# A change to a kernel

A Trainium2 kernel in raw Bass. Each change is traced through the code before it is run; then its result is given, and at the end why.

## The inputs

From the reference program:

~~~python
kernel_name = 'mk_flamingo_gated_d2_seqx_r8_758f5d'
~~~

The reference program's inputs, by name, type and shape:

~~~text
x: float32 [8, 128, 256]
ctx_2048: float32 [8, 128, 256]
g_xattn: float32 [2]
g_ffn: float32 [2]
L0_xattn_Wq: float32 [256, 256]
L0_xattn_Wk: float32 [256, 256]
L0_xattn_Wv: float32 [256, 256]
L0_ffn_gate_w: float32 [8, 256]
L0_ffn_W: float32 [256, 256]
L0_ffn_atoms: float32 [64, 2048]
L0_ffn_expert_atom_weights: float32 [8, 64]
L0_ffn_importance: float32 [8, 2048]
L0_ffn_mask_idx: int32 [2048]
L1_xattn_context_lens: int32 [1]
L1_xattn_Wq: float32 [256, 256]
L1_xattn_bq: float32 [256]
L1_xattn_gq: float32 [256]
L1_xattn_Wk: float32 [256, 256]
L1_xattn_bk: float32 [256]
L1_xattn_gk: float32 [256]
L1_xattn_Wv: float32 [256, 256]
L1_xattn_bv: float32 [256]
L1_xattn_Wk_img: float32 [256, 256]
L1_xattn_bk_img: float32 [256]
L1_xattn_gk_img: float32 [256]
L1_xattn_Wv_img: float32 [256, 256]
L1_xattn_bv_img: float32 [256]
L1_xattn_Wo: float32 [256, 256]
L1_xattn_bo: float32 [256]
L1_ffn_w_gate_up: float32 [2048, 256]
L1_ffn_w_down: float32 [256, 1024]
~~~

## The kernel

This version passes the check below. Parts that the changes do not touch are left out, as marked.

~~~python
from contextlib import ExitStack
import concourse.bass as bass
from concourse import mybir
F32 = mybir.dt.float32
F16 = mybir.dt.float16
BF16 = mybir.dt.bfloat16
I32 = mybir.dt.int32
U32 = mybir.dt.uint32
ALU = mybir.AluOpType
ACT = mybir.ActivationFunctionType
AX = mybir.AxisListType
P = 128
B, N, D = 8, 128, 256
KD = D // P
H0, DH0 = 32, 8
H1, DH1 = 16, 16
E, A, NS = 8, 64, 2048
NCH = NS // P
FF = 1024
LN_EPS, RMS_EPS, Q_EPS = 1e-5, 1e-6, 1e-5
ROUND = 1.5 * 2.0 ** 23
# ... lines 22 to 28 stand in the diff
a_s_pe a_exp a_pv_pe a_ot a_otok_pe a_rd a_att a_x
t_eq t_eqm t_cnt t_int t_new t_soft t_softact t_smt_pe t_smt t_dt_pe t_sig t_sigact t_wt
t_piece t_sum_pe t_vals t_zero t_zeroed t_stage t_scattered t_loaded b_table
# ... lines 32 to 38 stand in the diff
""".split()
class Tile:
    def __init__(self, pair, parity):
        self.pair, self.p = pair, parity
        self.b = pair * 2 + parity
        self.first = isinstance(pair, int) and self.b == 0
    def later(self, n):
        q = self.p + n
        return Tile(self.pair + q // 2, q % 2)
# ... lines 48 to 55 left out
def after(eng, sem, value):
    if not isinstance(value, int) or value > 0:
        eng.wait_ge(sem, value)
def wait_alone(eng, sem, value, s):
    eng.wait_ge(sem, value)
    eng.sem_inc(s["passed"], 1)
def strided(view, dims):
    return bass.AP(tensor=view.tensor, offset=view.offset, ap=[list(view.ap[0])] + [list(d) for d in dims])
def spread(dram, n):
    return bass.AP(tensor=dram.tensor, offset=dram.offset, ap=[[0, P], [1, n]])
def build(nc, x, ctx_t, g_xattn, g_ffn, a_wq, a_wkv, b_gate, b_w, b_atoms, b_eaw, b_imp, b_idx,
          c_wq, c_wkv, c_bqk, c_bv, c_gq, c_gk, c_wo, c_bo, d_wgu, d_wd, out):
    stack = ExitStack()
    with stack:
        def sb(name, shape, dt=F32):
            return stack.enter_context(nc.sbuf_tensor(name, shape, dt))
        s = {n: stack.enter_context(nc.semaphore(n)) for n in SEMAPHORES}
        pair = [stack.enter_context(nc.psum_tensor(f"banks{2 * i}_{2 * i + 1}", [P, 1024], F32)) for i in range(4)]
        bank = [pair[i // 2][:, (i % 2) * 512:(i % 2 + 1) * 512] for i in range(8)]
        def banks(first):
            return pair[first // 2][:, :]
        X = sb("X", [P, B, D])
        id32 = sb("id32", [P, P])
        id16 = sb("id16", [P, P], F16)
        idbf = sb("idbf", [P, P], BF16)
# ... lines 81 to 104 left out
        qs = [sb(f"qs{p}", [P, 8, P], F16) for p in range(2)]
        ks = [sb(f"ks{p}", [P, 8, P], F16) for p in range(2)]
        ve = [sb(f"ve{p}", [P, H0 * 32]) for p in range(2)]
        probs = [sb(f"probs{h}", [P, 16 * P]) for h in range(2)]
# ... lines 109 to 114 left out
        same_below = sb("same_below", [P, NS], BF16)
# ... lines 116 to 138 left out
        wb = sb("wb", [P, KD, D])
        gw = sb("gw", [P, KD, E])
        dw = sb("dw", [P, KD, E, D])
# ... lines 142 to 150 left out
        wqc = sb("wqc", [P, KD, D])
        wkvc = sb("wkvc", [P, KD, 2 * D])
        woc = sb("woc", [P, KD, D])
        bqk = sb("bqk", [P, 2 * D])
# ... lines 155 to 171 stand in the diff
        wgu = sb("wgu", [P, KD * 2 * FF])
        wd = sb("wd", [P, 8 * D])
        wgu_q = sb("wgu_q", [P, KD * 2 * FF], BF16)
        wd_q = sb("wd_q", [P, 8 * D], BF16)
# ... lines 176 to 189 left out
        xqt = [sb(f"xqt{p}", [P, KD, P], BF16) for p in range(2)]
# ... lines 191 to 198 left out
        def _(sp):
            sp.dma_start(X[:, 0:2, :], x[0:2].rearrange("b n d -> n b d")).then_inc(s["x_first"], 16)
            sp.dma_start(wqa[:, :, :], a_wq.rearrange("(k p) o -> p k o", p=P)).then_inc(s["wa_loaded"], 16)
# ... lines 202 to 206 left out
            sp.dma_start(wkva[:, :, :], a_wkv.rearrange("(k p) o -> p k o", p=P)).then_inc(s["wkv_loaded"], 16)
            load_ct(Tile(0, 1), 0)
            sp.dma_start(X[:, 2:B, :], x[2:B].rearrange("b n d -> n b d")).then_inc(s["x_rest"], 16)
# ... lines 210 to 213 left out
            sp.dma_start(wgu[:, :].rearrange("p (k o) -> p k o", k=KD), d_wgu.rearrange("(k p) o -> p k o", p=P)).then_inc(s["wgu_loaded"], 16)
# ... lines 215 to 220 left out
            sp.dma_start(woc[:, :, :], c_wo.rearrange("(k p) o -> p k o", p=P)).then_inc(s["wc_loaded"], 16)
            sp.dma_start(bqk[:, :], spread(c_bqk, 2 * D)).then_inc(s["cvec_loaded"], 16)
            sp.dma_start(bv[:, :], spread(c_bv, D)).then_inc(s["cvec_loaded"], 16)
# ... lines 224 to 230 left out
            sp.dma_start(table[:, :].rearrange("p (k n) -> p k n", k=KD),
                         scratch[0:D * D, :].rearrange("(k p n) e -> p k (n e)", p=P, k=KD)).then_inc(s["t_loaded"], 16)
# ... lines 233 to 235 left out
            with sp.Fori(0, B) as b:
                sp.wait_ge(s["d_out"], b + 1)
                sp.dma_start(out[b], X[:, b, :]).then_inc(s["stored"], 16)
            sp.wait_ge(s["stored"], 16 * B)
        @block.gpsimd
        def _(gp):
            gp.memset(id32[:, :], 0.0).then_inc(s["const_ready"], 1)
            gp.memset(ones[:, :], 1.0).then_inc(s["const_ready"], 1)
            gp.wait_ge(s["const_ready"], 2)
            gp.affine_select(out=id32[:, :], in_=id32[:, :], compare_op=ALU.not_equal, fill=1.0, base=0,
                             pattern=[[-1, P]], channel_multiplier=1).then_inc(s["const_ready"], 1)
            gp.memset(neghalf[:, :], -0.5)
            gp.memset(eps[:, 0:1], LN_EPS)
            gp.memset(eps[:, 1:2], D * RMS_EPS).then_inc(s["const_ready"], 1)
            gp.wait_ge(s["const_ready"], 4)
            gp.tensor_copy(id16[:, :], id32[:, :]).then_inc(s["const_ready"], 1)
            gp.tensor_copy(idbf[:, :], id32[:, :]).then_inc(s["const_ready"], 1)
            def ln_rstd(stage, t):
                T = stage * B + t.b
                gp.wait_ge(s["ln_mv"], T + 1)
                gp.tensor_tensor(veps[:, :], mv[:, 1:2], eps[:, 0:1], ALU.add).then_inc(s["ln_veps"], 1)
                gp.wait_ge(s["ln_veps"], T + 1)
                gp.tensor_tensor(rstd[:, :], veps[:, :], neghalf[:, 0:1], ALU.pow).then_inc(s["ln_rstd"], 1)
            def low_parts(t, hi, norm, done, width):
                reps = D // width
                q3 = qkn[:, 0:D].rearrange("p (h d) -> p h d", d=width).unsqueeze(2).broadcast_to([P, reps, 2, width])
                k3 = qkn[:, D:2 * D].rearrange("p (h d) -> p h d", d=width).unsqueeze(2).broadcast_to([P, reps, 2, width])
# ... lines 263 to 265 left out
                gp.tensor_tensor(q4[:, :, 2:4, :], q3, q4[:, :, 0:2, :], ALU.subtract).then_inc(s[done], 1)
                gp.wait_ge(s[hi], 2 * t.b + 2)
                gp.tensor_tensor(k4[:, :, 1:4:2, :], k3, k4[:, :, 0:3:2, :], ALU.subtract).then_inc(s[done], 1)
            def scatter(j):
# ... lines 270 to 273 left out
                gp.indirect_dma_start(out=scratch, out_offset=bass.IndirectOffsetOnAxis(ap=stage_idx[:, 0:1], axis=0),
                                      in_=stage_val[:, :], in_offset=None, compute_op=ALU.add)\
# ... lines 276 to 278 left out
            gp.iota(iota8[:, :], pattern=[[1, 8]], base=0, channel_multiplier=0, allow_small_or_imprecise_dtypes=True)
            gp.iota(dump[:, :], pattern=[[0, NCH]], base=D * D, channel_multiplier=1, allow_small_or_imprecise_dtypes=True)
            gp.memset(below[:, :], 0.0).then_inc(s["const_ready"], 1)
            gp.wait_ge(s["const_ready"], 7)
            gp.affine_select(out=below[:, :], in_=below[:, :], compare_op=ALU.is_gt, fill=1.0, base=1,
                             pattern=[[1, P]], channel_multiplier=-1).then_inc(s["const_ready"], 1)
            gp.memset(table[:, :], 0.0).then_inc(s["t_zero"], 1)
# ... lines 286 to 291 stand in the diff
                    ln_rstd(0, t.later(2))
                    if not t.first:
                        scatter(chunk)
                if ahead >= 1:
# ... lines 296 to 300 left out
                    scatter(0)
                elif ahead >= 2:
                    scatter(chunk + 1)
                    scatter(chunk + 2)
# ... lines 305 to 310 stand in the diff
            over_batches(gp, batch_b)
            def rms_c(t):
                gp.wait_ge(s["c_sq"], 2 * t.b + 2)
                gp.tensor_tensor(ssce[:, :], ssc[:, :], eps[:, 1:2].broadcast_to([P, 2]), ALU.add).then_inc(s["c_sse"], 1)
# ... lines 315 to 319 left out
            low_parts(Tile(0, 0), "c_hi", "c_norm", "c_lo", DH1)
            rms_c(Tile(0, 1))
            def batch_c(t, ahead):
                if ahead >= 1:
                    low_parts(t.later(1), "c_hi", "c_norm", "c_lo", DH1)
# ... lines 325 to 331 left out
            def batch_d(t, ahead):
# ... lines 333 to 335 left out
                gp.tensor_scalar(hr, hid, hm[:, 2:3], ROUND, ALU.mult, ALU.add).then_inc(s["d_hround"], 1)
            over_batches(gp, batch_d)
        @block.scalar
        def _(act):
# ... lines 340 to 342 left out
            act.dma_start(idx_col[:, :], b_idx.rearrange("(c p) -> p c", p=P), allow_slow_non_contiguous=True).then_inc(s["idx_loaded"], 16)
            act.dma_start(idx_row, spread(b_idx, NS)).then_inc(s["idx_loaded"], 16)
            act.dma_start(gains[:, 0:2], spread(g_xattn, 2)).then_inc(s["small_loaded"], 16)
            act.dma_start(gains[:, 2:4], spread(g_ffn, 2)).then_inc(s["small_loaded"], 16)
# ... lines 347 to 350 left out
            def square_a(t):
# ... lines 352 to 355 left out
                act.activation(qk_raw, QKA[:, :], ACT.Copy).then_inc(s["a_raw"], 1)
            def copy_v_a(t):
                act.wait_ge(s["kv_pe"], t.b + 1)
                after(act, s["a_pv_pe"], 2 * t.b - 2)
                for R, nr in ((0, 3), (1, 3), (2, 2)):
                    src = strided(XVA[:, 96 * R:], [[32, nr], [8, 4], [1, 8]])
                    dst = strided(ve[t.p][:, 384 * R:], [[137, nr], [32, 4], [1, 8]])
# ... lines 363 to 373 left out
            def copy_qs(t, ready, src, done):
                act.wait_ge(s[ready], t.b + 1)
                act.activation(qs[t.p][:, :, :].rearrange("p w n -> p (w n)"), src, ACT.Copy).then_inc(s[done], 1)
            def exp_a(t, step):
                half, pair = step // 2, step % 2
                act.wait_ge(s["a_s_pe"], 4 * t.b + step + 1)
                act.activation(probs[half][:, pair * 1024:(pair + 1) * 1024], banks(2 * pair), ACT.Exp,
                               scale=float(DH0) ** 0.5 * ROOT_UNIT ** 2).then_inc(s["a_exp"], 1)
            def copy_ot(t):
                act.wait_ge(s["a_pv_pe"], 2 * t.b + 2)
                after(act, s["a_otok_pe"], t.b)
                act.activation(ots[:, :], OTA[:, 0:384], ACT.Copy).then_inc(s["a_ot"], 1)
            t0, t1 = Tile(0, 0), Tile(0, 1)
# ... lines 387 to 390 left out
            act.activation(sig[:, :], imp[:, :], ACT.Exp, scale=-1.0).then_inc(s["t_sigact"], 1)
            square_a(t0)
            act.wait_ge(s["ve_ready"], 3)
# ... lines 394 to 396 left out
            act.wait_ge(s["small_loaded"], 32)
# ... lines 398 to 401 left out
            def gate_exp(t):
                act.wait_ge(s["b_gate"], GATE * t.b + 3)
                act.activation(gsm[:, 1:2], gsm[:, 0:1], ACT.Exp).then_inc(s["b_exp"], 1)
# ... lines 405 to 433 left out
            def below_mask(t):
                act.wait_ge(s["w_tern"], 2 * t.b + 1)
                for i, (w, n) in enumerate(((wgu, 512), (wd, 256))):
                    at = slice(512 * i, 512 * i + n)
                    act.activation(sgn[:, at], w[:, bass.ds(t.b * n, n)], ACT.Sign, bias=wlim[:, i, 0:1]).then_inc(s["w_sign"], 1)
                    act.wait_ge(s["w_sign"], 2 * t.b + i + 1)
                    act.activation(neg[:, at], sgn[:, at], ACT.Relu, scale=-1.0).then_inc(s["w_mask"], 1)
            act.wait_ge(s["w_scale"], 5)
            below_mask(t0)
            def square_c(t):
                act.wait_ge(s["c_qkb"], t.b + 1)
                after(act, s["c_sq"], 2 * t.b)
                for i in range(2):
                    act.activation(junk[:, i * D:(i + 1) * D], qkn_raw[:, i * D:(i + 1) * D], ACT.Square,
                                   accum_out=ssc[:, i:i + 1]).then_inc(s["c_sq"], 1)
            qkn_raw = sq
            def batch_b(t, ahead):
# ... lines 451 to 453 left out
                    below_mask(t.later(1))
                else:
                    copy_xt(2, t0, bank[7][:, 0:256])
# ... lines 457 to 478 stand in the diff
            def batch_c(t, ahead):
                exp_c(t, 0)
                if ahead >= 1:
                    high_parts(t.later(1), ("c_norm", 2 * t.later(1).b + 2), DH1, "c_stk_pe", "c_hi")
# ... lines 483 to 494 stand in the diff
                    copy_ont(t.later(-1))
            over_batches(act, batch_c)
            def copy_xqt(t):
                act.wait_ge(s["d_xqt_pe"], t.b + 1)
                act.activation(xqt[t.p][:, :, :].rearrange("p k n -> p (k n)"), bank[4][:, :].bitcast(BF16)[:, 0:256],
                               ACT.Copy).then_inc(s["d_xqt"], 1)
            def tanh_d(t, h):
# ... lines 502 to 504 left out
                act.activation(th[:, h * 512:(h + 1) * 512], bank[2 * h][:, :], ACT.Tanh, scale=alpha[t.p][:, 1:2])\
                   .then_inc(s["d_th"], 1)
            def ints_d(t):
                act.wait_ge(s["d_hround"], t.b + 1)
                after(act, s["d_hqt_pe"], t.b)
                act.activation(hq[:, :], hr, ACT.Copy, bias=-ROUND).then_inc(s["d_hq"], 1)
            def copy_hqt(t):
                act.wait_ge(s["d_hqt_pe"], t.b + 1)
                after(act, s["d_down_pe"], t.b)
                act.activation(hqt[:, :, :].rearrange("p k n -> p (k n)"), bank[5][:, :].bitcast(BF16), ACT.Copy)\
# ... lines 515 to 519 left out
            copy_xqt(t1)
# ... lines 521 to 532 left out
        def _(pe):
            mm, tr = nc.tensor.matmul, nc.tensor.transpose
            t0, t1 = Tile(0, 0), Tile(0, 1)
# ... lines 536 to 566 left out
            def scores_a(t, step):
# ... lines 568 to 572 left out
                for g in range(4):
                    for j in range(2):
                        h4 = 2 * pair + j
                        rows = slice(32 * h4, 32 * h4 + 32)
# ... lines 577 to 600 left out
            pe.wait_ge(s["const_ready"], 3)
            xn_a(t0)
            pe.wait_ge(s["wa_loaded"], 16)
            pe.wait_ge(s["wkv_loaded"], 16)
            qkv_a(t0)
            pe.wait_ge(s["t_soft"], 3)
            tr(OTA[0:A, 256:256 + E], eaw_soft[:, :], id32[0:E, 0:E]).then_inc(s["t_smt_pe"], 1)
# ... lines 608 to 613 left out
            pe.wait_ge(s["const_ready"], 6)
# ... lines 615 to 673 left out
            mm(bank[5][:, 0:2], ones[:, :], wsum[:, :], start=True, stop=True).then_inc(s["w_sum_pe"], 1)
            pe.wait_ge(s["b_table"], 2 * KD)
# ... lines 676 to 682 left out
            def v_c(t):
                pe.wait_ge(s[f"ct_loaded{t.p}"], 16 * (B // 2) + t.pair * 16 + 16)
                after(pe, s["c_ot"], t.b - 1)
                project(bank[6][:, 0:D], ct[t.p], lambda k: wkvc[:, k, D:2 * D]).then_inc(s["kv_pe"], 1)
            def q_c(t):
                pe.wait_ge(s["ln_xt"], 2 * B + t.b + 1)
                project(bank[7][:, 0:D], xt[t.p], lambda k: wqc[:, k, :]).then_inc(s["c_qk_pe"], 1)
            def batch_b(t, ahead):
# ... lines 691 to 704 left out
                    logits(t.later(1))
                else:
                    q_c(t0)
                experts(t, 3)
# ... lines 709 to 757 stand in the diff
                pe.wait_ge(s["c_on"], t.b + 1)
                for k in range(KD):
                    last = tr(bank[7][:, k * P:(k + 1) * P], on[:, k * P:(k + 1) * P], id32[:, :])
                last.then_inc(s["c_ont_pe"], 1)
            def out_c(t):
                pe.wait_ge(s["c_ont"], t.b + 1)
                project(bank[7][:, 0:D], ont, lambda k: woc[:, k, :]).then_inc(s["c_wo_pe"], 1)
            stack_q_c(t0)
            pe.wait_ge(s["w_scale"], 3)
            stack_k_c(t0)
            k_c(t1)
            xn_c(t1)
            q_c(t1)
# ... lines 771 to 782 stand in the diff
                    xn_c(t.later(2))
# ... lines 784 to 805 stand in the diff
            def turn_xq(t):
                pe.wait_ge(s["d_xq"], t.b + 1)
                after(pe, s["d_xqt"], t.b)
                for k in range(KD):
                    last = tr(bank[4][:, :].bitcast(BF16)[:, k * P:(k + 1) * P], xq[:, k * P:(k + 1) * P], idbf[:, :])
                last.then_inc(s["d_xqt_pe"], 1)
            def up(t):
                pe.wait_ge(s["d_xqt"], t.b + 1)
                for h in range(2):
                    after(pe, s["d_h"], 2 * t.b + h - 1)
                    for part in range(2):
                        for k in range(KD):
                            at = k * 2 * FF + part * FF + h * 512
                            last = mm(bank[2 * h + part][:, :], xqt[t.p][:, k, :], wgu_q[:, at:at + 512],
                                      start=(k == 0), stop=(k == KD - 1))
                    last.then_inc(s["d_up_pe"], 1)
            def turn_hq(t):
                pe.wait_ge(s["d_hq"], t.b + 1)
                after(pe, s["d_hqt"], t.b)
                for k in range(8):
                    last = tr(bank[5][:, :].bitcast(BF16)[:, k * P:(k + 1) * P], hq[:, k * P:(k + 1) * P], idbf[:, :])
                last.then_inc(s["d_hqt_pe"], 1)
            def down(t):
                pe.wait_ge(s["d_hqt"], t.b + 1)
                after(pe, s["d_out"], t.b)
                for k in range(8):
# ... lines 832 to 838 stand in the diff
            t7 = Tile(3, 1)
            turn_out_c(t7)
            turn_on(t7)
# ... lines 842 to 851 left out
        def _(v):
            t0, t1 = Tile(0, 0), Tile(0, 1)
            def row(t):
                return X[:, bass.ds(t.b, 1), :].rearrange("p a d -> p (a d)")
# ... lines 856 to 860 left out
            def normalise(stage, t):
# ... lines 862 to 865 left out
                v.tensor_scalar(xn[:, :], row(t), mv[:, 0:1], rstd[:, 0:1], ALU.subtract, ALU.mult)\
                 .then_inc(s["ln_xn"], 1)
            def layer_norm(stage, t):
                measure(stage, t)
                normalise(stage, t)
            def by_head(view, h, d):
                return view.rearrange("p (h d) -> p h d", d=d)
            def sums_a(t):
                v.wait_ge(s["a_sq"], t.b + 1)
                v.tensor_reduce(ss[:, :], by_head(sq[:, :], 2 * H0, DH0), AX.X, ALU.add).then_inc(s["a_ss"], 1)
            def root_a(t):
                R = ROOT * t.b
# ... lines 878 to 880 left out
                v.tensor_scalar(a, ss[:, :], float(DH0) * RMS_EPS, None, ALU.add).then_inc(s["a_rs"], 1)
                v.wait_ge(s["a_rs"], R + 1)
                v.tensor_scalar(y.bitcast(I32), a.bitcast(I32), -0.5, float(0x5F3759DF), ALU.mult, ALU.add).then_inc(s["a_rs"], 1)
                for i in range(2):
# ... lines 885 to 889 left out
                    v.scalar_tensor_tensor(h, other, -10.0 / 3.0, other, ALU.add, ALU.mult).then_inc(s["a_rs"], 1)
                    v.wait_ge(s["a_rs"], R + 4 * i + 5)
                    v.scalar_tensor_tensor(h if i else other, h, 5.0, y, ALU.add, ALU.mult).then_inc(s["a_rs"], 1)
                    y, other = other, y
            def norm_a(t):
# ... lines 895 to 897 left out
                v.tensor_tensor(by_head(qkn[:, :], 2 * H0, DH0), by_head(qk_raw, 2 * H0, DH0),
                                rs[:, :].unsqueeze(2).broadcast_to([P, 2 * H0, DH0]), ALU.mult).then_inc(s["a_qkn"], 1)
            def copy_ks(t, ready, src, done):
                v.wait_ge(s[ready], t.b + 1)
                v.tensor_copy(ks[t.p][:, :, :].rearrange("p w n -> p (w n)"), src).then_inc(s[done], 1)
            def output_a(t):
# ... lines 904 to 906 left out
                v.reciprocal(strided(rd[:, 24:], [[1, 4], [4, 2]]),
                             strided(OTA[:, 264:], [[32, 4], [9, 2]])).then_inc(s["a_rd"], 1)
# ... lines 909 to 915 left out
                v.scalar_tensor_tensor(row(t), att[:, :], tg[:, 0:1], row(t), ALU.mult, ALU.add).then_inc(s["a_x"], 1)
            v.memset(ve[0][:, :], 0.0).then_inc(s["ve_ready"], 1)
            v.memset(ve[1][:, :], 0.0).then_inc(s["ve_ready"], 1)
            v.wait_ge(s["ve_ready"], 2)
# ... lines 920 to 922 left out
            last.then_inc(s["ve_ready"], 1)
            def softmax_of_atoms():
                v.wait_ge(s["atoms_loaded"], 48)
                v.tensor_reduce(eaw_max[:, :], eaw[:, :], AX.X, ALU.max, negate=True).then_inc(s["t_soft"], 1)
                v.wait_ge(s["t_softact"], 1)
                v.reciprocal(eaw_max[:, :], eaw_sum[:, :]).then_inc(s["t_soft"], 1)
# ... lines 929 to 932 left out
            def sigmoid():
                v.wait_ge(s["t_sigact"], 1)
                v.tensor_scalar(rest[:, :], sig[:, :], 1.0, None, ALU.add).then_inc(s["t_sig"], 1)
                v.wait_ge(s["t_sig"], 1)
                v.reciprocal(imp[:, :], rest[:, :]).then_inc(s["t_sig"], 1)
            def compare_positions():
                v.wait_ge(s["idx_loaded"], 32)
                v.tensor_tensor(same[:, :].rearrange("p (c n) -> p c n", c=NCH), idx_row.rearrange("p (c n) -> p c n", c=NCH),
                                idx_col[:, :].unsqueeze(2).broadcast_to([P, NCH, P]), ALU.is_equal).then_inc(s["t_eq"], 1)
# ... lines 942 to 947 left out
                v.scalar_tensor_tensor(rowid[:, :], cf[:, :], float(D), rf[:, :], ALU.mult, ALU.add).then_inc(s["t_new"], 1)
            def weighted_values():
# ... lines 950 to 955 left out
                v.tensor_tensor(rest[:, :], wt[:, :], piece[0][:, :], ALU.subtract).then_inc(s["t_piece"], 1)
# ... lines 957 to 962 left out
            def number_rows():
# ... lines 964 to 976 left out
                v.tensor_tensor(cf[:, :], rf[:, :], rowid[:, :], ALU.add).then_inc(s["t_new"], 1)
                v.wait_ge(s["t_new"], 7)
                v.tensor_copy(newid[:, :], cf[:, :]).then_inc(s["t_new"], 2)
            def merge_table(k, half):
# ... lines 981 to 985 left out
                v.tensor_tensor(dw[:, k, of, :], by_e[:, of, :], wb[:, k, :].unsqueeze(1).broadcast_to([P, E // 2, D]),
                                ALU.add).then_inc(s["b_table"], 1)
            def choose(t):
# ... lines 989 to 994 left out
                v.tensor_tensor(gsm[:, 0:1], m8[:, 1:2], m8[:, 0:1], ALU.subtract).then_inc(s["b_gate"], 1)
                v.max_index(i8[:, :], m8[:, :], l8[:, :]).then_inc(s["b_gate"], 1)
            def gates(t):
                G = GATE * t.b
                v.wait_ge(s["b_exp"], t.b + 1)
                v.tensor_scalar(gsm[:, 2:3], gsm[:, 1:2], 1.0, None, ALU.add).then_inc(s["b_gate"], 1)
# ... lines 1001 to 1003 left out
                v.reciprocal(gsm[:, 3:4], gsm[:, 2:3]).then_inc(s["b_gate"], 1)
# ... lines 1005 to 1007 left out
                v.scalar_tensor_tensor(oh[:, 0, :], iota8[:, :], i2[:, 0:1], oh[:, 1, :], ALU.is_equal, ALU.add).then_inc(s["b_gate"], 1)
# ... lines 1009 to 1011 left out
            v.wait_ge(s["x_first"], 16)
# ... lines 1013 to 1023 left out
            v.wait_ge(s["x_rest"], 16)
            v.wait_ge(s["tanh_done"], 1)
            def batch_a(t, ahead):
# ... lines 1027 to 1047 left out
                if ahead == 0:
# ... lines 1049 to 1056 left out
                    v.tensor_reduce(wsum[:, :], wabs[:, :, :], AX.X, ALU.add).then_inc(s["w_sum"], 2)
            over_batches(v, batch_a)
            output_a(Tile(3, 1))
            def ternary(t):
                for i, (w, wq, n) in enumerate(((wgu, wgu_q, 512), (wd, wd_q, 256))):
                    v.wait_ge(s["w_mask"], 2 * t.b + i + 1)
                    v.scalar_tensor_tensor(wq[:, bass.ds(t.b * n, n)], w[:, bass.ds(t.b * n, n)], wlim[:, i, 0:1],
                                           neg[:, 512 * i:512 * i + n], ALU.is_gt, ALU.subtract).then_inc(s["w_tern"], 1)
            def combine(t, unit):
# ... lines 1066 to 1068 left out
                for j in range(2):
                    e = 2 * unit + j
                    v.wait_ge(s["b_y"], 8 * t.b + e + 8)
                    v.scalar_tensor_tensor(row(t), bank[unit][:, j * D:(j + 1) * D], gate[t.p][:, e:e + 1], row(t),
                                           ALU.mult, ALU.add).then_inc(s["b_y"], 1)
# ... lines 1074 to 1086 left out
            v.wait_ge(s["c_vec"], 1)
            v.tensor_reduce(gscale[:, 0:1], gqk[:, 0, :], AX.X, ALU.max, apply_absolute_value=True).then_inc(s["c_vec"], 1)
            v.wait_ge(s["c_vec"], 2)
            v.tensor_scalar(gscale[:, 0:1], gscale[:, 0:1], 1e-30, None, ALU.max).then_inc(s["c_vec"], 1)
# ... lines 1091 to 1105 stand in the diff
            def norm_c(t):
                v.wait_ge(s["c_rs"], t.b + 1)
                after(v, s["c_lo"], 2 * t.b)
                v.scalar_tensor_tensor(qkn[:, 0:D], sq[:, 0:D], rsc[:, 0:1], gqk[:, 1, :], ALU.mult, ALU.mult)\
                 .then_inc(s["c_norm"], 1)
                v.tensor_scalar(qkn[:, D:2 * D], sq[:, D:2 * D], rsc[:, 1:2], float(D) ** 0.5, ALU.mult, ALU.mult).then_inc(s["c_norm"], 1)
            def batch_b(t, ahead):
# ... lines 1113 to 1115 left out
                    measure(2, t0)
                combine(t, 0)
                if ahead == 0:
                    normalise(2, t0)
# ... lines 1120 to 1126 stand in the diff
                    choose(t.later(1))
                else:
                    bias_qk(t0)
                if ahead >= 2:
# ... lines 1131 to 1133 left out
                    norm_c(t0)
                if ahead >= 1:
                    gates(t.later(1))
            over_batches(v, batch_b)
# ... lines 1138 to 1162 stand in the diff
                v.wait_ge(s["c_wo"], t.b + 1)
                v.scalar_tensor_tensor(row(t), wo_out[:, :], tg[:, 1:2], row(t), ALU.mult, ALU.add).then_inc(s["c_x"], 1)
            def quantise(t):
                v.wait_ge(s["ln_xn"], 3 * B + t.b + 1)
                v.tensor_reduce(am[:, :], xn[:, :], AX.X, ALU.max, apply_absolute_value=True).then_inc(s["d_amax"], 1)
# ... lines 1168 to 1170 left out
                v.reciprocal(xsc[:, 0:1], ac[:, :]).then_inc(s["d_scale"], 1)
# ... lines 1172 to 1178 left out
                v.tensor_scalar(xr[:, :], xn[:, :], xsc[:, 1:2], ROUND, ALU.mult, ALU.add).then_inc(s["d_round"], 1)
                v.wait_ge(s["d_round"], t.b + 1)
                after(v, s["d_xqt_pe"], t.b)
                v.tensor_scalar(xq[:, :], xr[:, :], -ROUND, None, ALU.add).then_inc(s["d_xq"], 1)
            def copy_ks_c(t):
                copy_ks(t, "c_stk_pe", bank[5][:, :].bitcast(F16), "c_ks")
            v.wait_ge(s["b_y"], 8 + 8 * B)
            layer_norm(2, t1)
            copy_ks_c(t0)
            bias_qk(t1)
# ... lines 1189 to 1210 stand in the diff
                if ahead >= 2:
# ... lines 1212 to 1228 stand in the diff
            quantise(t1)
            def swiglu(t, h):
                cols = slice(512 * h, 512 * h + 512)
                v.wait_ge(s["d_th"], 2 * t.b + h + 1)
                v.scalar_tensor_tensor(u[:, cols], th[:, cols], 1.0, bank[2 * h + 1][:, :], ALU.add, ALU.mult).then_inc(s["d_u"], 1)
# ... lines 1234 to 1236 left out
                v.scalar_tensor_tensor(hid[:, cols], bank[2 * h][:, :], alpha[t.p][:, 2:3], u[:, cols], ALU.mult, ALU.mult)\
                 .then_inc(s["d_h"], 1)
            def hidden_scale(t):
                v.wait_ge(s["d_h"], 2 * t.b + 2)
                v.tensor_reduce(hm[:, 0:1], hid, AX.X, ALU.max, apply_absolute_value=True).then_inc(s["d_hmax"], 1)
# ... lines 1242 to 1244 left out
                v.reciprocal(hm[:, 0:1], hm[:, 1:2]).then_inc(s["d_hscale"], 1)
# ... lines 1246 to 1249 left out
            def output_d(t):
                v.wait_ge(s["d_beta"], t.b + 1)
                v.wait_ge(s["d_down_pe"], t.b + 1)
                v.scalar_tensor_tensor(row(t), bank[6][:, 0:D], alpha[t.p][:, 3:4], row(t), ALU.mult, ALU.add).then_inc(s["d_out"], 1)
# ... lines 1254 to 1312 left out
~~~

## The check

Each version is built for the chip and then run in the instruction-level simulator with its race detector on. The run must end, and the outputs must be finite and agree with the reference within bounds. A version can fail by a data race, a semaphore race, a deadlock, NaN or inf, wrong values, a read of memory that it has not written, or a refusal by the build. The simulator fills memory that was never written with NaN and refuses most reads of bytes that still belong to an earlier tile.

## Change 1, to the kernel above

~~~diff
--- before.py
+++ after.py
@@ -22,7 +22,7 @@
 ROOT_UNIT = 9 / 64
 ROOT, GATE = 10, 10
 SEMAPHORES = """
-passed const_ready ve_ready x_first x_rest ct_loaded0 ct_loaded1 wa_loaded wkv_loaded small_loaded idx_loaded
+passed c_pick const_ready ve_ready x_first x_rest ct_loaded0 ct_loaded1 wa_loaded wkv_loaded small_loaded idx_loaded
 atoms_loaded wb_loaded wc_loaded cvec_loaded wgu_loaded wd_loaded tanh_done
 ln_stats ln_mv ln_veps ln_rstd ln_xn ln_xt_pe ln_xt
 a_qk_pe kv_pe a_sq a_raw a_ss a_rs a_qkn a_v a_hi a_lo a_stq_pe a_stk_pe a_qs a_ks
@@ -32,7 +32,7 @@
 w_abs w_sum w_sum_pe w_scale w_sign w_mask w_tern
 b_log_pe b_gate b_exp b_y_pe b_y
 c_vec c_qkb c_vb c_qk_pe c_sq c_sse c_rs c_norm c_hi c_lo c_stq_pe c_stk_pe c_qs c_ks
-c_s_pe c_max c_nb c_exp c_pt_pe c_pt c_pv_pe c_ot c_otok_pe c_rd c_on c_ont_pe c_ont c_wo_pe c_wo
+c_s_pe c_max c_neg c_neg_t_pe c_neg_t c_shifted_pe c_exp c_pv_pe c_ot c_otok_pe c_rd c_on c_ont_pe c_ont c_wo_pe c_wo
 c_x
 d_amax d_scale d_round d_xq d_xqt_pe d_xqt d_up_pe d_th d_u d_h d_hmax d_hscale d_hround d_hq
 d_hqt_pe d_hqt d_down_pe d_beta d_out stored
@@ -155,17 +155,17 @@
         bv = sb("bv", [P, D])
         bo = sb("bo", [P, D])
         gqk = sb("gqk", [P, 2, D])
-        gscale = sb("gscale", [P, 4])
+        gscale = sb("gscale", [P, 3])
         ssc = sb("ssc", [P, 2])
         ssce = sb("ssce", [P, 2])
         rsc = sb("rsc", [P, 2])
         vce = [sb(f"vce{p}", [P, H1 * 32]) for p in range(2)]
         mx = sb("mx", [P, H1])
-        nb = sb("nb", [P, H1])
-        den = [sb(f"den{p}", [P, H1]) for p in range(2)]
-        pc, pts = probs
-        otc = sb("otc", [P, D])
-        rdc = [sb(f"rdc{p}", [P, H1]) for p in range(2)]
+        mneg = sb("mneg", [P, 2 * H1], BF16)
+        mneg_t = sb("mneg_t", [2 * H1, P], BF16)
+        pick = same_below[0:2 * H1, :]
+        otc = sb("otc", [P, 4 * P])
+        rdc = sb("rdc", [P, H1])
         on = sb("on", [P, D])
         ont = sb("ont", [P, KD, P])
         wo_out = sb("wo_out", [P, D])
@@ -286,6 +286,9 @@
             low_parts(Tile(0, 0), "a_hi", "a_qkn", "a_lo", DH0)
             gp.memset(vce[0][:, :], 0.0)
             gp.memset(vce[1][:, :], 0.0).then_inc(s["const_ready"], 1)
+            gp.wait_ge(s["const_ready"], 9)
+            for p in range(2):
+                gp.memset(strided(vce[p][:, 16:], [[32, H1], [1, 1]]), 1.0).then_inc(s["const_ready"], 1)
             def batch_a(t, ahead):
                 chunk = 3 * t.b - 2
                 if ahead >= 2:
@@ -305,6 +308,11 @@
             over_batches(gp, batch_a)
             ln_rstd(1, Tile(0, 0))
             ln_rstd(1, Tile(0, 1))
+            gp.memset(pick, 0.0).then_inc(s["c_pick"], 1)
+            for i in range(2):
+                gp.wait_ge(s["c_pick"], i + 1)
+                gp.affine_select(out=pick, in_=pick, compare_op=ALU.not_equal, fill=1.0, base=-H1 * i,
+                                 pattern=[[-1, H1], [0, P]], channel_multiplier=1).then_inc(s["c_pick"], 1)
             def batch_b(t, ahead):
                 if ahead >= 2:
                     ln_rstd(1, t.later(2))
@@ -457,22 +465,19 @@
                     square_c(t0)
                     high_parts(t0, ("c_norm", 2), DH1, "c_stk_pe", "c_hi")
             over_batches(act, batch_b)
-            def exp_c(t, k):
-                act.wait_ge(s["c_nb"], 2 * t.b + k // 2 + 1)
-                after(act, s["c_pt_pe"], 4 * t.b - 3 + k)
-                for i in range(4):
-                    at = 4 * k + i
-                    act.activation(pc[:, at * P:(at + 1) * P], bank[k][:, i * P:(i + 1) * P],
-                                   ACT.Exp, bias=nb[:, at:at + 1], scale=gscale[:, 2:3],
-                                   accum_out=den[t.p][:, at:at + 1]).then_inc(s["c_exp"], 1)
+            def exp_c(t, step):
+                act.wait_ge(s["c_shifted_pe"], 2 * t.b + step + 1)
+                after(act, s["c_pv_pe"], 2 * t.b - 2)
+                act.activation(probs[t.p][:, step * 1024:(step + 1) * 1024], banks(2), ACT.Exp, scale=gscale[:, 2:3])\
+                   .then_inc(s["c_exp"], 1)
             def copy_ont(t):
                 act.wait_ge(s["c_ont_pe"], t.b + 1)
                 act.activation(ont[:, :, :].rearrange("p k n -> p (k n)"), bank[7][:, 0:256], ACT.Copy)\
                    .then_inc(s["c_ont"], 1)
             def copy_otc(t):
-                act.wait_ge(s["c_pv_pe"], 4 * t.b + 4)
+                act.wait_ge(s["c_pv_pe"], 2 * t.b + 2)
                 after(act, s["c_otok_pe"], t.b)
-                act.activation(otc[:, :], bank[6][:, 0:256], ACT.Copy).then_inc(s["c_ot"], 1)
+                act.activation(otc[:, :], bank[6][:, :], ACT.Copy).then_inc(s["c_ot"], 1)
             copy_qs(t0, "c_stq_pe", bank[4][:, :].bitcast(F16), "c_qs")
             copy_xt(2, t1, bank[7][:, 0:256])
             square_c(t1)
@@ -483,12 +488,10 @@
                 if not t.first:
                     copy_otc(t.later(-1))
                 exp_c(t, 1)
-                exp_c(t, 2)
                 if ahead >= 2:
                     copy_xt(2, t.later(2), bank[7][:, 0:256])
                 if ahead >= 1:
                     copy_qs(t.later(1), "c_stq_pe", bank[4][:, :].bitcast(F16), "c_qs")
-                exp_c(t, 3)
                 if ahead >= 2:
                     square_c(t.later(2))
                 if not t.first:
@@ -709,49 +712,58 @@
             over_batches(pe, batch_b)
             def stack_q_c(t):
                 pe.wait_ge(s["c_lo"], 2 * t.b + 1)
-                after(pe, s["c_pt"], 4 * t.b - 3)
+                after(pe, s["c_max"], 2 * t.b)
                 turn_stack(stq, bank[4], "c_stq_pe")
             def stack_k_c(t):
                 pe.wait_ge(s["c_lo"], 2 * t.b + 2)
-                after(pe, s["c_pt"], 4 * t.b - 2)
+                after(pe, s["c_max"], 2 * t.b)
                 turn_stack(stk, bank[5], "c_stk_pe")
             def scores_c(t, step):
                 if step == 0:
                     pe.wait_ge(s["c_qs"], t.b + 1)
                     pe.wait_ge(s["c_ks"], t.b + 1)
-                after(pe, s["c_exp"], 16 * t.b - 8 + 8 * step)
+                    after(pe, s["c_neg_t"], t.b)
                 for w4 in range(4):
                     for j in range(2):
                         rows = slice(64 * j, 64 * j + 64)
                         w = 4 * step + w4
-                        last = mm(bank[2 * step + j][:, w4 * P:(w4 + 1) * P], qs[t.p][rows, w, :], ks[t.p][rows, w, :],
+                        last = mm(bank[4 * step + j][:, w4 * P:(w4 + 1) * P], qs[t.p][rows, w, :], ks[t.p][rows, w, :],
                                   start=True, stop=True)
                 last.then_inc(s["c_s_pe"], 1)
-            def turn_probs(t, k):
-                pe.wait_ge(s["c_exp"], 16 * t.b + 4 * k + 4)
-                after(pe, s["c_pt"], 4 * t.b + k - 1)
-                if k >= 2:
-                    pe.wait_ge(s["c_qs" if k == 2 else "c_ks"], min(t.b + 2, B) if isinstance(t.b, int) else t.b + 2)
-                for i in range(4):
-                    at = 4 * k + i
-                    last = tr(bank[4 + k % 2][:, i * P:(i + 1) * P], pc[:, at * P:(at + 1) * P], id32[:, :])
-                last.then_inc(s["c_pt_pe"], 1)
-            def pv_c(t, k):
-                step, j = k // 2, k % 2
-                pe.wait_ge(s["c_pt"], 4 * t.b + k + 1)
-                if k == 0:
+            def turn_maxima(t):
+                pe.wait_ge(s["c_neg"], 2 * t.b + 2)
+                tr(bank[0][:, :].bitcast(BF16)[0:2 * H1, 0:P], mneg[:, :], idbf[:, :]).then_inc(s["c_neg_t_pe"], 1)
+            def shifted_c(t, step):
+                pe.wait_ge(s["c_neg_t"], t.b + 1)
+                after(pe, s["c_exp"], 2 * t.b - 1 + step)
+                for w4 in range(4):
+                    for j in range(2):
+                        rows = slice(64 * j, 64 * j + 64)
+                        w = 4 * step + w4
+                        h = 2 * w + j
+                        dst = bank[2 + j][:, w4 * P:(w4 + 1) * P]
+                        mm(dst, ks[t.p][rows, w, :], qs[t.p][rows, w, :], start=True, stop=False)
+                        last = mm(dst, pick[:, h * P:(h + 1) * P], mneg_t[:, :], start=False, stop=True)
+                last.then_inc(s["c_shifted_pe"], 1)
+            def pv_c(t, step):
+                pe.wait_ge(s["c_exp"], 2 * t.b + step + 1)
+                if step == 0:
                     pe.wait_ge(s["c_vb"], min(t.b + 2, B) if isinstance(t.b, int) else t.b + 2)
                     after(pe, s["c_ot"], t.b)
                 for w4 in range(4):
-                    h = 2 * (4 * step + w4) + j
-                    last = mm(bank[6][32 * w4:32 * w4 + 32, step * P:(step + 1) * P], vce[t.p][:, 32 * h:32 * h + 32],
-                              pts[:, (4 * k + w4) * P:(4 * k + w4 + 1) * P], start=(j == 0), stop=(j == 1))
+                    for j in range(2):
+                        i = 2 * w4 + j
+                        h = 8 * step + i
+                        last = mm(bank[6][32 * (i % 4):32 * (i % 4) + 32, (2 * step + i // 4) * P:(2 * step + i // 4 + 1) * P],
+                                  vce[t.p][:, 32 * h:32 * h + 32],
+                                  probs[t.p][:, step * 1024 + j * 512 + w4 * P:step * 1024 + j * 512 + (w4 + 1) * P],
+                                  start=True, stop=True)
                 last.then_inc(s["c_pv_pe"], 1)
             def turn_out_c(t):
                 pe.wait_ge(s["c_ot"], t.b + 1)
                 after(pe, s["c_wo"], t.b)
                 pe.wait_ge(s["c_qkb"], min(t.b + 4, B) if isinstance(t.b, int) else t.b + 4)
-                for k in range(KD):
+                for k in range(4):
                     last = tr(bank[7][:, k * P:(k + 1) * P], otc[:, k * P:(k + 1) * P], id32[:, :])
                 last.then_inc(s["c_otok_pe"], 1)
             def turn_on(t):
@@ -771,12 +783,14 @@
             pe.wait_ge(s["b_y"], 8 * B + 8)
             scores_c(t0, 0)
             scores_c(t0, 1)
+            turn_maxima(t0)
+            pe.wait_ge(s["c_pick"], 3)
             def batch_c(t, ahead):
                 prev, nxt = t.later(-1), t.later(1)
-                turn_probs(t, 0)
+                shifted_c(t, 0)
                 if ahead >= 2:
                     k_c(t.later(2))
-                turn_probs(t, 1)
+                shifted_c(t, 1)
                 if ahead >= 1:
                     stack_q_c(nxt)
                 if ahead >= 2:
@@ -784,22 +798,19 @@
                 if ahead >= 1:
                     stack_k_c(nxt)
                     v_c(nxt)
+                if ahead >= 2:
+                    q_c(t.later(2))
                 pv_c(t, 0)
-                if ahead >= 2:
-                    q_c(t.later(2))
-                pv_c(t, 1)
                 if ahead >= 1:
                     scores_c(nxt, 0)
+                    scores_c(nxt, 1)
                 if not t.first:
                     turn_out_c(prev)
-                turn_probs(t, 2)
+                pv_c(t, 1)
                 if not t.first:
                     turn_on(prev)
-                pv_c(t, 2)
-                turn_probs(t, 3)
-                pv_c(t, 3)
-                if ahead >= 1:
-                    scores_c(nxt, 1)
+                if ahead >= 1:
+                    turn_maxima(nxt)
                 if not t.first:
                     out_c(prev)
             over_batches(pe, batch_c)
@@ -832,7 +843,7 @@
                     last = mm(bank[6][:, 0:D], hqt[:, k, :], wd_q[:, k * D:(k + 1) * D], start=(k == 0), stop=(k == 7))
                 last.then_inc(s["d_down_pe"], 1)
             pe.wait_ge(s["w_tern"], 2 * B + 1)
-            pe.wait_ge(s["c_pt"], 4 * B)
+            pe.wait_ge(s["c_max"], 2 * B)
             turn_xq(t0)
             up(t0)
             turn_xq(t1)
@@ -1091,15 +1102,13 @@
             v.wait_ge(s["c_vec"], 3)
             v.reciprocal(gscale[:, 1:2], gscale[:, 0:1]).then_inc(s["c_vec"], 1)
             v.tensor_scalar(gscale[:, 2:3], gscale[:, 0:1], float(DH1) ** -0.5, None, ALU.mult)
-            v.tensor_scalar(gscale[:, 3:4], gscale[:, 0:1], -float(DH1) ** -0.5, None, ALU.mult)
             v.wait_ge(s["c_vec"], 4)
             v.tensor_scalar(gqk[:, 1, :], gqk[:, 0, :], gscale[:, 1:2], float(D) ** 0.5, ALU.mult, ALU.mult).then_inc(s["c_vec"], 1)
             v.wait_ge(s["c_vec"], 5)
             def bias_v(t):
                 v.wait_ge(s["kv_pe"], B + t.b + 1)
-                v.tensor_tensor(strided(vce[t.p][:, 0:], [[64, 8], [48, 2], [1, 16]]),
-                                strided(bank[6][:, 0:], [[32, 8], [16, 2], [1, 16]]),
-                                strided(bv[:, 0:], [[32, 8], [16, 2], [1, 16]]), ALU.add).then_inc(s["c_vb"], 1)
+                v.tensor_tensor(strided(vce[t.p][:, 0:], [[32, H1], [1, DH1]]), by_head(bank[6][:, 0:D], H1, DH1),
+                                by_head(bv[:, :], H1, DH1), ALU.add).then_inc(s["c_vb"], 1)
             def bias_qk(t):
                 v.wait_ge(s["c_qk_pe"], t.b + 1)
                 v.tensor_tensor(sq[:, :], bank[7][:, :], bqk[:, :], ALU.add).then_inc(s["c_qkb"], 1)
@@ -1120,7 +1129,7 @@
                 combine(t, 1)
                 ternary(t)
                 if ahead == 0:
-                    v.wait_ge(s["const_ready"], 9)
+                    v.wait_ge(s["const_ready"], 11)
                     bias_v(t0)
                 combine(t, 2)
                 if ahead >= 1:
@@ -1138,25 +1147,28 @@
             def maxima(t, step):
                 cols = slice(8 * step, 8 * step + 8)
                 v.wait_ge(s["c_s_pe"], 2 * t.b + step + 1)
-                v.tensor_reduce(mx[:, cols], banks(2 * step).rearrange("p (h m) -> p h m", m=P), AX.X, ALU.max)\
+                if step == 0:
+                    after(v, s["c_neg"], 2 * t.b)
+                v.tensor_reduce(mx[:, cols].rearrange("p (w j) -> p j w", j=2),
+                                banks(4 * step).rearrange("p (j w m) -> p j w m", j=2, m=P), AX.X, ALU.max)\
                  .then_inc(s["c_max"], 1)
-                v.wait_ge(s["c_max"], 2 * t.b + step + 1)
-                after(v, s["c_exp"], 16 * t.b - 8 + 8 * step)
-                v.tensor_scalar(nb[:, cols], mx[:, cols], gscale[:, 3:4], None, ALU.mult).then_inc(s["c_nb"], 1)
-            def copy_pt(t, k):
-                v.wait_ge(s["c_pt_pe"], 4 * t.b + k + 1)
-                if k == 0:
-                    after(v, s["c_pv_pe"], 4 * t.b)
-                v.tensor_copy(pts[:, k * 512:(k + 1) * 512], bank[4 + k % 2][:, :]).then_inc(s["c_pt"], 1)
+            def negate_maxima(t):
+                v.wait_ge(s["c_max"], 2 * t.b + 2)
+                after(v, s["c_neg_t_pe"], t.b)
+                v.tensor_scalar(mneg[:, 0:H1], mx[:, :], -1.0, None, ALU.mult).then_inc(s["c_neg"], 1)
+                v.wait_ge(s["c_neg"], 2 * t.b + 1)
+                v.scalar_tensor_tensor(mneg[:, H1:2 * H1], mx[:, :], -1.0, mneg[:, 0:H1], ALU.mult, ALU.subtract)\
+                 .then_inc(s["c_neg"], 1)
+            def copy_maxima(t):
+                v.wait_ge(s["c_neg_t_pe"], t.b + 1)
+                v.tensor_copy(mneg_t[:, :], bank[0][:, :].bitcast(BF16)[0:2 * H1, 0:P]).then_inc(s["c_neg_t"], 1)
             def output_c(t):
                 v.wait_ge(s["c_otok_pe"], t.b + 1)
+                after(v, s["c_on"], t.b)
+                v.reciprocal(rdc[:, :].unsqueeze(2), strided(bank[7][:, DH1:], [[32, H1], [1, 1]])).then_inc(s["c_rd"], 1)
                 v.wait_ge(s["c_rd"], t.b + 1)
-                v.tensor_tensor(by_head(on[:, :], H1, DH1), by_head(bank[7][:, 0:D], H1, DH1),
-                                rdc[t.p][:, :].unsqueeze(2).broadcast_to([P, H1, DH1]), ALU.mult).then_inc(s["c_on"], 1)
-            def inverse_den(t):
-                v.wait_ge(s["c_exp"], 16 * t.b + 16)
-                v.reciprocal(strided(rdc[t.p][:, 0:], [[8, 2], [1, 2], [2, 4]]), den[t.p][:, :].rearrange("p (s j w) -> p s j w", s=2, j=2))\
-                 .then_inc(s["c_rd"], 1)
+                v.tensor_tensor(by_head(on[:, :], H1, DH1), strided(bank[7][:, 0:], [[32, H1], [1, DH1]]),
+                                rdc[:, :].unsqueeze(2).broadcast_to([P, H1, DH1]), ALU.mult).then_inc(s["c_on"], 1)
             def residual_c(t):
                 v.wait_ge(s["c_wo_pe"], t.b + 1)
                 v.tensor_tensor(wo_out[:, :], bank[7][:, 0:D], bo[:, :], ALU.add).then_inc(s["c_wo"], 1)
@@ -1189,22 +1201,22 @@
             norm_c(t1)
             maxima(t0, 0)
             maxima(t0, 1)
+            negate_maxima(t0)
+            copy_maxima(t0)
             def batch_c(t, ahead):
                 prev, nxt = t.later(-1), t.later(1)
                 if ahead >= 2:
                     measure(2, t.later(2))
                 if not isinstance(t.b, int) or t.b >= 2:
                     residual_c(t.later(-2))
-                copy_pt(t, 0)
                 if ahead >= 2:
                     normalise(2, t.later(2))
                 if ahead == 0:
                     v.wait_ge(s["c_x"], B - 2)
                     v.wait_ge(s["ln_xt_pe"], 3 * B)
                     layer_norm(3, t0)
-                copy_pt(t, 1)
-                if ahead == 0:
                     quantise(t0)
+                    layer_norm(3, t1)
                 if ahead >= 1:
                     copy_ks_c(nxt)
                     bias_v(nxt)
@@ -1212,17 +1224,14 @@
                     bias_qk(t.later(2))
                 if ahead >= 1:
                     maxima(nxt, 0)
+                    maxima(nxt, 1)
+                    negate_maxima(nxt)
                 if not t.first:
                     output_c(prev)
-                copy_pt(t, 2)
                 if ahead >= 2:
                     norm_c(t.later(2))
-                if ahead == 0:
-                    layer_norm(3, t1)
-                copy_pt(t, 3)
-                inverse_den(t)
-                if ahead >= 1:
-                    maxima(nxt, 1)
+                if ahead >= 1:
+                    copy_maxima(nxt)
             over_batches(v, batch_c)
             t7 = Tile(3, 1)
             residual_c(t7.later(-1))
~~~

### Trace

1. Hunks in order.
 - Semaphores: `c_pick` added; `c_nb c_pt_pe c_pt` dropped; `c_neg c_neg_t_pe c_neg_t c_shifted_pe` added.
 - Buffers: `gscale` 3 wide; `mneg`, `mneg_t` in bf16; `pick` aliases `same_below[0:32]`; `otc` 512 wide; one `rdc`; `nb`, `den`, `pc`, `pts` gone.
 - GpSimd: column 16 of every 32 in `vce` set to 1.0 (`const_ready` 10, 11); `pick` built before `batch_b` (`c_pick` 1 to 3).
 - ScalarE: `exp_c` has 2 steps, reads `banks(2)`, writes `probs[t.p]`; `copy_otc` copies all of bank 6.
 - TensorE: scores go to banks 0, 1, 4, 5; `turn_maxima` to bank 0; `shifted_c` to banks 2, 3; `pv_c` has 2 steps; `turn_out_c` makes 4 transposes; the tail waits on `c_max`.
 - VectorE: `bias_v` layout; `const_ready` 11; maxima, negation and their copy; `output_c` divides by the denominator found in bank 7; batch order.

2. Constants. After the two zero memsets the count is 9, which the old wait `v.wait_ge(s["const_ready"], 9)` confirms. The new `gp.wait_ge(s["const_ready"], 9)` orders zeros before ones, and two increments reach 11, the value VectorE awaits before `bias_v(t0)`. `bias_v` writes columns 0..15 of each 32, so column 16 keeps its 1.0.

3. `pick`. It has 32 partitions and 2048 columns; the pattern `[[-1, H1], [0, P]]` covers 16*128 = 2048. Pass i sets 1.0 where partition = 16i + h, so head h selects rows h and 16+h. The counts 1, 2, 3 chain the memset and both selects, and TensorE waits `c_pick` 3. Is the old content of `same_below` dead by then? Its readers are among the lines left out (964 to 976); the scatters and the `ln_mv` waits precede the memset on GpSimd, but the deciding reads are not printed. No finding.

4. Scores and maxima, nxt = 1. `scores_c(nxt, 0)` waits `c_qs` 2, `c_ks` 2 and `c_neg_t` 1. The last means `copy_maxima(t0)` has read bank 0, and before it both maxima of tile 0 had read banks 0, 1, 4, 5. Banks 4 and 5 also hold the stacks for tile 1, whose copies `c_qs` and `c_ks` cover. Step 1 follows on the same queue under these waits. `stack_q_c(nxt)` waits `c_max` 2, both maxima of tile 0. These banks are guarded.

5. Negated maxima. `negate_maxima` waits `c_max` 2t+2 and `c_neg_t_pe` t, so `mneg` is free. The second op waits `c_neg` 2t+1 before it reads the high half. `turn_maxima` waits `c_neg` 2t+2, and the transpose [128,32] to [32,128] stays bf16 with `idbf`. `copy_maxima` writes `mneg_t`. Is that after `shifted_c(t-1)` has read it? For nxt it waits `c_neg_t_pe` nxt+1; that transpose stands after `shifted_c(t, 1)` on TensorE, and the Trainium skill says matmuls complete in program order. That reuse is ordered.

6. `shifted_c` against `exp_c`. Both steps write the same memory: `dst = bank[2 + j][:, w4 * P:(w4 + 1) * P]`, banks 2 and 3, with no dependence on step. `exp_c` reads `banks(2)`, again banks 2 and 3, in both steps, and increments `c_exp` once per step, so tile t step s finishes at 2t+s+1. Before step s overwrites the banks, the count must therefore be 2t+s. The code waits `after(pe, s["c_exp"], 2 * t.b - 1 + step)`, one fewer. Does another wait make up the difference?
 - Tile 0, step 0: value -1, no wait, and no earlier exp reads the banks. Harmless.
 - Tile 0, step 1: value 0, and `after` emits nothing for 0. Needed: 1.
 - Tile 3, step 0: waits 5, needed 6. Just before, `pv_c(2, 1)` waited `c_exp` 2*2+1+1 = 6, so this one is covered.
 - Tile 3, step 1: waits 6, needed 7. Not covered by `pv_c(2, 1)`.
 - Tile 7, step 1: waits 14, needed 15.

7. What stands between the two calls? Only `if ahead >= 2: k_c(t.later(2))`. Its body is left out, but in the last two tiles it is not called at all. For tile 7, `shifted_c(t, 0)` and `shifted_c(t, 1)` are adjacent on TensorE, and the second's waits, `c_neg_t` 8 and `c_exp` 14, were already met at the first: `pv_c(6, 1)` waited `c_exp` 14. Meanwhile `exp_c(7, 0)` waits `c_shifted_pe` 15, which the last matmul of step 0 raises. From then on ScalarE reads banks 2 and 3 while TensorE writes them for step 1, and nothing orders the two.

8. Could `pv_c(t, 0)` supply the order? It waits `c_exp` 2t+1, the missing value, but it comes after `shifted_c(t, 1)`, `stack_q_c`, `stack_k_c` and `v_c`. It is too late. The Trainium skill's PSUM page says a TensorE write and a ScalarE read in one bank and quadrant at once raise a collision, and that the read mostly returns wrong data. Besides the conflict, step 0's logits are overwritten, so heads 0 to 7 could take the exponentials of heads 8 to 15.

9. A second place in the same function: for j = 1 the score matmul uses rows 64..127 and its accumulating partner `pick` uses rows 0..31, both into bank 3. The Trainium skill warns that writes from different row tiles of one tiling mode to one bank and quadrant need software ordering; whether the warning covers a matmul on 64 rows and one on 32, which may not be of one tiling mode, is not checked here. Whether the detector models this within TensorE is not shown. It ranks below the step 6 fault.

10. Remaining places. `probs[t.p]`: `exp_c` waits `c_pv_pe` 2t-2, the end of tile t-2, which last used that parity. `pv_c(t, 0)` waits `c_ot` t before writing bank 6. The head layout agrees: i = 2*w4+j goes to quadrant i%4, column block 2*step + i//4, so head h lands at 32h after the transposes, and the denominator at 32h+16. `turn_out_c` fills all of bank 7 after `c_qkb` prev+4, when `bias_qk` has read both halves; `turn_on` waits `c_on` before overwriting. The tail's `c_max` 16 covers bank 4 for `turn_xq`.

11. Weighing: the wait on `c_exp` in `shifted_c` is one short, and for step 1 no other edge restores it. The overwrite of banks 2 and 3 against ScalarE's read is unordered in the printed code on every schedule, so the race detector should report it before the outputs are compared. Forecast: a data race on PSUM, with wrong values as the consequence behind it.

Verdict before the run: it fails with a data race (chance of passing: 4 in 100).

### Result

The version failed with a data race.

~~~text
PsumBankConflict: PSUM bank conflict (core 0): Activation READ(banks2_3) and the earlier PE WRITE(banks2_3) both use PSUM bank 2, partitions 0-31, and nothing orders them: the earlier instruction is PE instruction #968 and engine Activation is only synchronized with PE instructions through #953.
Prior Instruction I-2446 :  PE Matmult out=[dt.float32@banks2_3_set+384:[[1024, 128], [1, 128]]] in=[dt.float16@qs0_set+896:[[1024, 64], [1, 128]], dt.float16@ks0_set+896:[[1024, 64], [1, 128]]] start_tensor_calc=True stop_tensor_calc=False tile_size=(64, 128) tile_position=(0, 0) 
Current Instruction I-1103 : ACT Activation wait:S[c_shifted_pe]>=1 out=[dt.float32@probs0_set:[[2048, 128], [1, 1024]]] in=[dt.float32@banks2_3_set:[[1024, 128], [1, 1024]], 0, dt.float32@gscale_set+2:[[3, 128], [1, 1]], 0] func=ActivationFunctionType.Exp  update:S[c_exp]++1
~~~

## Trying a fix

Step 6 found this fault. PE #968, I-2446, writes bank 2 from `qs0_set+896`, so w = 7 of step 1, tile 0. I-1103 is `exp_c` step 0, waiting on `c_shifted_pe` 1. The `c_exp` wait must be `2 * t.b + step`.

~~~diff
--- before.py
+++ after.py
@@ -736,5 +736,5 @@
             def shifted_c(t, step):
                 pe.wait_ge(s["c_neg_t"], t.b + 1)
-                after(pe, s["c_exp"], 2 * t.b - 1 + step)
+                after(pe, s["c_exp"], 2 * t.b + step)
                 for w4 in range(4):
                     for j in range(2):
~~~

Each step now waits for every earlier exponential before it overwrites banks 2 and 3. No cycle appears: ScalarE issues `exp_c(t, 0)` first in its batch, and it needs only step 0 of `shifted_c` and an older `c_pv_pe`. The remaining risk lies in faults hidden so far: the reuse of `same_below` as `pick`, or a left-out user of `probs` or bank 7. The row-tile concern of step 9 is unchanged. A pass is likely. Chance of passing: 80 in 100.

The patched version passed the check.

The run confirms that `2 * t.b + step` orders banks 2 and 3 as the check requires, and that no hidden fault stops it; it was not run on a chip. The patch cures the fault. It gives up the overlap of step 1's matmuls with step 0's exponentials, which was the race itself while both steps share two banks. The run does not settle the row tiles of step 9.

## Why change 1 failed

The deciding rule comes from the Trainium skill's PSUM page: two engines on one bank and quadrant need ordering. Before the change, `scores_c` gave each step its own two banks and waited for `16 * t.b - 8 + 8 * step`, all of the previous tile's exponentials of that step. The fault is one that a chip would meet too. That page says the collision raises an error and readers mostly get wrong data, and step 0's logits could also be overwritten.

The trace in hindsight. Step 6 decided it, and it holds: it listed tile 0, step 1 as one short, with no wait emitted. Step 7 argued tile 7 instead, because the body of `k_c` is left out; the message now shows that `k_c` gave no order in tile 0. Step 8 holds too.

Step 9's second place, score rows 64..127 and `pick` rows 0..31 writing bank 3, is also in the patched version. The simulator pass does not settle it for a chip. Step 3 rested on left-out readers of `same_below`; the passing run raised no complaint there.

To carry over. When two steps reuse the same PSUM banks, count the reader's increments per step and check that the writer's wait, or another edge, covers all earlier reads of those banks, especially at the first tile, where a value of 0 emits no wait.
